# A change to a kernel

A Trainium2 kernel in raw Bass for eight cores. Each change is traced through the code before it is run; then its result is given, and at the end why.

## The inputs

From the reference program:

~~~python
kernel_name = 'mk_seq_preln_d1_jaxref_1024_4da2b6'
~~~

The reference program's inputs, by name, type and shape, before any split over the cores:

~~~text
L0_attn_hidden_states: float32 [8, 2048, 1024]
L0_attn_Wq: float32 [1024, 1024]
L0_attn_bq: float32 [1024]
L0_attn_Wk: float32 [1024, 1024]
L0_attn_bk: float32 [1024]
L0_attn_Wv: float32 [1024, 1024]
L0_attn_bv: float32 [1024]
L0_attn_Wo: float32 [1024, 1024]
L0_attn_bo: float32 [1024]
L0_ffn_wqkv: float32 [2, 1024, 1536]
L0_ffn_q_scale: float32 [2, 64]
L0_ffn_k_scale: float32 [2, 64]
L0_ffn_wo: float32 [2, 512, 1024]
L0_ffn_ln_g: float32 [2, 1024]
L0_ffn_ln_b: float32 [2, 1024]
L0_ffn_w1: float32 [2, 1024, 5460]
L0_ffn_b1: float32 [2, 5460]
L0_ffn_w2: float32 [2, 2730, 1024]
L0_ffn_b2: float32 [2, 1024]
~~~

## The kernel

This version passes the check below. Parts that the changes do not touch are left out, as marked.

~~~python
import contextlib
import numpy as np
import ml_dtypes
import concourse.bass as bass
import concourse.mybir as mybir
from concourse.bass_utils import run_bass_kernel_spmd
F32 = mybir.dt.float32
BF16 = mybir.dt.bfloat16
AF = mybir.ActivationFunctionType
ALU = mybir.AluOpType
AX = mybir.AxisListType
BF = ml_dtypes.bfloat16
N = 2048
DM = 1024
NT = 16
# ... lines 16 to 19 left out
def _outer_rope_tables():
# ... lines 21 to 25 left out
    cos = np.zeros((N, 64), np.float64)
    sin = np.zeros((N, 64), np.float64)
    for c, pos in enumerate((f_ids, h_ids, w_ids)):
# ... lines 29 to 31 left out
        cos[:, c * 20:(c + 1) * 20] = np.concatenate([np.cos(freq), np.cos(freq)], -1)
        sin[:, c * 20:(c + 1) * 20] = np.concatenate([np.sin(freq), np.sin(freq)], -1)
    cos[:, 60:] = 1.0
    sin[:, 60:] = 0.0
# ... lines 36 to 41 left out
    return cos, sin, R
def _inner_xpos_tables():
# ... lines 44 to 52 left out
    return (np.cos(freqs) * scale, np.sin(freqs) * scale,
            np.cos(freqs) / scale, np.sin(freqs) / scale)
# ... lines 55 to 65 left out
def host_constants():
    c = {}
    both = lambda a: np.ascontiguousarray(np.concatenate([a.T, a.T], 0))
    cosO, sinO, R_O = _outer_rope_tables()
    c["cosO"] = both(cosO).astype(BF)
    c["sinO"] = both(sinO).astype(BF)
# ... lines 72 to 81 left out
def host_weights(w):
# ... lines 83 to 94 left out
    o["bv_rep"] = np.ascontiguousarray(np.broadcast_to(first_heads_first(w["L0_attn_bv"]), (128, 1024)))
# ... lines 96 to 131 left out
class Sem:
    def __init__(self, handle, table, known):
        self.handle, self.table, self.known, self.count = handle, table, known, 0
    def up(self, *key, by=1):
        self.count += by
        self.table[key] = self.count
        return self.handle, by
    def at(self, *key):
        return self.handle, self.table[key] if self.known else 1
# ... lines 141 to 151 left out
def build_program(values, known):
# ... lines 153 to 157 left out
    dconst = {nm: nc.dram_tensor("c_" + nm, list(a.shape),
# ... lines 159 to 161 left out
    wshapes = {
        "wq_t": (8, 128, 1024), "wk_t": (8, 128, 1024), "wv_r": (8, 128, 1024),
        "wo_r": (8, 128, 1024), "par": (128, 160), "bv_rep": (128, 1024), "bo_rep": (128, 1024),
# ... lines 165 to 170 left out
    dw = {nm: nc.dram_tensor(nm, list(sh), F32, kind="ExternalInput").ap()
# ... lines 172 to 181 left out
    with stack:
# ... lines 183 to 204 left out
        va = SB("va", [128, NT, 8, 3, 64], BF16, outer)
# ... lines 206 to 210 left out
        cosO = SB("cosO", [128, N], BF16, outer); sinO = SB("sinO", [128, N], BF16, outer)
# ... lines 212 to 218 left out
        b_rep = SB("b_rep", [128, 1024], F32, outer)
# ... lines 220 to 239 left out
        inner = contextlib.ExitStack()
        xfT = SB("xfT", [128, DC, 2052], F32, inner)
        xb = SB("xb", [128, DC, 2052], BF16, inner)
        tab = contextlib.ExitStack()
        cq8 = SB("cq8", [128, N], BF16, tab); sq8 = SB("sq8", [128, N], BF16, tab)
        ckb = SB("ckb", [128, N], BF16, tab); skb = SB("skb", [128, N], BF16, tab)
        tab.close()
        w1 = [SB(f"w1_{i}", [128, 1024], BF16, inner) for i in range(5)]
        x2 = [SB(f"x2_{i}", [128, 512], BF16, inner) for i in (6, 7)]
        xc = [SB(f"xc{i}", [128, 512], F32, inner) for i in range(2)]
        att = contextlib.ExitStack()
        CAi = SB("CAi", [128, 512], F32, att); CBi = SB("CBi", [128, 512], F32, att)
        rdi = SB("rdi", [128, 512], F32, att)
        qri = [SB(f"qri{i}", [128, 512], BF16, att) for i in range(2)]
        wvi_st = contextlib.ExitStack()
        wvi = SB("wvi", [128, DC, 512], BF16, wvi_st)
        wvi_st.close()
        Ei = [SB(f"Ei{i}", [128, 2, 512], BF16, att) for i in range(4)]
        att.close()
        fin = contextlib.ExitStack()
        xr = [SB(f"xr{i}", [128, 1024], F32, fin) for i in range(4)]
        fin.close()
        hn = SB("hn", [128, DC, 1024], BF16, inner)
        vst = contextlib.ExitStack()
        last = contextlib.ExitStack()
        El = [SB(f"El{i}", [128, 2, 512], BF16, last) for i in range(4)]
        CAl = SB("CAl", [128, 512], F32, last); CBl = SB("CBl", [128, 512], F32, last)
        rdl = SB("rdl", [128, 512], F32, last)
        xc += [SB(f"xc{i}", [128, 512], F32, last) for i in (2, 3)]
        last.close()
        vi = SB("vi", [128, 4, NT, 3, 64], BF16, vst)
        cxi = SB("cxi", [128, 4, N], BF16, vst)
        more = contextlib.ExitStack()
        w1 += [SB(f"w1_{i}", [128, 1024], BF16, more) for i in (5, 6)]
        more.close()
        qi1 = SB("qi1", [128, N], BF16, vst)
        wst = contextlib.ExitStack()
        qi0 = SB("qi0", [128, N], BF16, wst); ki0 = SB("ki0", [128, N], BF16, wst)
        wst.close()
        woi = SB("woi", [128, 4, 1024], BF16, vst)
        more = contextlib.ExitStack()
        w1 += [SB("w1_7", [128, 1024], BF16, more)]
        more.close()
        ki1 = SB("ki1", [128, N], BF16, vst)
        wqi = [SB(f"wqi{i}", [128, 1024], BF16, vst) for i in range(3)]
        qi = (qi0, qi1); ki = (ki0, ki1)
        vst.close()
        h2 = SB("h2", [128, NU, 1024], BF16, inner)
        w2 = [SB(f"w2_{i}", [128, 11 * 128], BF16, inner) for i in range(5)]
        gg = [SB(f"gg{i}", [128, 512], BF16, inner) for i in range(2)]
        SB("pad3", [128, 1152], BF16, inner)
        rot_st = contextlib.ExitStack()
        sqi = [SB(f"sqi{i}", [128, 512], BF16, rot_st) for i in range(2)]
        u1 = [SB(f"u1_{i}", [128, 512], F32, rot_st) for i in range(2)]
        u2 = [SB(f"u2_{i}", [128, 512], F32, rot_st) for i in range(2)]
        rn = [SB(f"rn{i}", [128, 512], F32, rot_st) for i in range(2)]
        rot_st.close()
        mu = [SB(f"mu{i}", [128, 512], F32, inner) for i in range(2)]
        rs = [SB(f"rs{i}", [128, 512], F32, inner) for i in range(2)]
        x2 = [SB(f"x2_{i}", [128, 512], BF16, inner) for i in range(6)] + x2
        inner.close()
        XS = [ctxT.bitcast(F32)[:, i, :] for i in range(8)]
        HT = lambda c, t0, w: hT[:, c, t0:t0 + w]
        XB = lambda c, t0, w: xb[:, c, t0 + (c < 4):t0 + (c < 4) + w]
        XF = lambda c, t0, w: xfT[:, c, t0 + (c < 4):t0 + (c < 4) + w]
        cst = sem("const_loaded"); idl = sem("idb_loaded"); ini = sem("memset_done"); vones = sem("va_ones")
        x_ld = ring("x_loaded", 8)
        bst = sem("row_stats"); rlv = sem("row_lnvar"); rrs = sem("row_rstd"); h_rdy = sem("h_ready")
        h_tp = sem("h_transposed"); hT_ev = sem("hT_evicted")
        wv_ld = ring("wv_loaded", 8); v_mm = sem("v_mm"); v_ev = sem("v_evicted")
        bvr = sem("bv_loaded")
        def sp_x_tile(e, t):
            if t >= 8:
                e.wait_ge(*h_rdy.at(t - 8))
            e.dma_start(XS[t % 8], x_d[t * 128:(t + 1) * 128, :]).then_inc(*x_ld[t % 8].up(t, by=16))
        def sp_ln1(e):
            sp_x_tile(e, 0)
            e.dma_start(mats, dconst["mats"]).then_inc(*idl.up("idb", by=16))
            for t in (1, 2, 3):
                sp_x_tile(e, t)
# ... lines 320 to 341 stand in the diff
            for i in range(2):
                e.bn_stats(bns[:, t % 2, i * 6:(i + 1) * 6],
                           src[:, i * 512:(i + 1) * 512]).then_inc(*bst.up(ph, t, i))
            e.wait_ge(*bst.at(ph, t, 1))
            e.bn_aggr(bnm[:, t % 2, :], bns[:, t % 2, :]).then_inc(*bst.up(ph, t))
            e.wait_ge(*bst.at(ph, t))
            e.tensor_scalar(nmean[:, t % 2:t % 2 + 1], bnm[:, t % 2, 0:1], -1.0, None, ALU.mult,
                            ALU.bypass).then_inc(*bst.up(ph, t, "neg"))
        def act_row_rstd(e, ph, t):
            e.wait_ge(*bst.at(ph, t))
            e.activation(lnv[:, t % 2:t % 2 + 1], bnm[:, t % 2, 1:2], AF.Ln,
                         bias=eps5).then_inc(*rlv.up(ph, t))
            e.wait_ge(*rlv.at(ph, t))
            i = t % 2
            e.activation(rstd[:, i:i + 1], lnv[:, i:i + 1], AF.Exp, scale=-0.5).then_inc(*rrs.up(ph, t))
            e.wait_ge(*bst.at(ph, t, "neg"))
            e.wait_ge(*rrs.at(ph, t))
            e.activation(nmr[:, i:i + 1], rstd[:, i:i + 1], AF.Identity,
                         scale=nmean[:, i:i + 1]).then_inc(*rrs.up(ph, t, "mean"))
            e.wait_ge(*rrs.at(ph, t, "mean"))
        def dve_ln1(e):
            e.memset(ones, 1.0).then_inc(*ini.up("ones"))
# ... lines 364 to 370 stand in the diff
                s, r = divmod(t - 6, 4)
                for j in (2 * s, 2 * s + 1):
                    if r == 0 and 0 <= s < 4:
                        dve_qk_raw(e, 0, j)
                    elif r == 1 and 0 <= s < 4:
# ... lines 376 to 387 stand in the diff
            pairs = lambda a: a.rearrange("p (a d) -> p a d", a=8)
            e.tensor_tensor(va[:, t, :, 2 * h, :], pairs(BANK[n % 4]), pairs(b_rep[:, h * 512:(h + 1) * 512]),
                            ALU.add).then_inc(*v_ev.up(n))
        def act_ln1(e):
            e.wait_ge(*ini.at("ln125"))
            e.activation(lnv[:, 0:1], eps5, AF.Ln).then_inc(*rlv.up("tables"))
            e.wait_ge(*rlv.at("tables"))
            for t in range(NT + 1):
                if t < NT:
                    i = t % 2
                    act_row_rstd(e, 0, t)
                    if t >= 2:
                        e.wait_ge(*h_tp.at(t - 2))
                    e.activation(h1[i], XS[t % 8], AF.Identity, bias=nmr[:, i:i + 1],
                                 scale=rstd[:, i:i + 1]).then_inc(*h_rdy.up(t))
                if t >= 1:
                    e.wait_ge(*h_tp.at(t - 1))
                    e.copy(hT[:, :, (t - 1) * 128:t * 128],
                           TP1[(t - 1) % 2].rearrange("p (c n) -> p c n", c=DC)).then_inc(*hT_ev.up(t - 1))
# ... lines 407 to 418 stand in the diff
                if s == 1:
                    for g in (1, 2, 3):
                        pool_wqk(e, g)
                for j in (2 * s, 2 * s + 1):
                    pool_qk_sum(e, 0, j)
                for t in range(4 * s, 4 * s + 4):
                    e.memset(va[:, t, :, 1, :], 1.0).then_inc(*vones.up(t))
            vones.up("ones", by=0)
            for c in range(DC):
                if c == 0:
                    e.wait_ge(*v_mm.at(2 * NT - 1))
                e.dma_start(wvo[:, c, :], dw["wo_r"][c]).then_inc(*wo_ld.up(c, by=16))
        def pe_v(e, n):
            t, h = V_ORDER[n]
            e.wait_ge(*hT_ev.at(t))
            if n >= 4:
                e.wait_ge(*v_ev.at(n - 4))
            for c in range(DC):
                if t == 0 and c % 2 == 0:
                    e.wait_ge(*wv_ld[4 * h + c // 2].at("wv"))
                i = e.matmul(BANK[n % 4], HT(c, t * 128, 128), wvo[:, c, h * 512:(h + 1) * 512],
                             start=c == 0, stop=c == 7)
# ... lines 441 to 449 stand in the diff
                    e.wait_ge(*h_rdy.at(t))
                    if t >= 2:
                        e.wait_ge(*hT_ev.at(t - 2))
                    for c in range(DC):
# ... lines 454 to 469 stand in the diff
        bd_q = sem("bound_qk"); bd_p = sem("bound_prod"); bd_sw = sem("bound_swap")
        bd_m = sem("bound_max"); bd_l = sem("bound_ln"); bd_e = sem("bound_exp"); bd_n = sem("bound_neg")
        wo_ld = sem("wo_loaded")
        FLB = [FL[:, 0:512], FL[:, 512:1024]]
        def wqk_of(g):
            return wqk[(g - 1) % 3] if g else wqk0
        def pool_wqk(e, g):
            for i, nm in ((0, "wq_t"), (1, "wk_t")):
                if g >= 4:
                    e.wait_ge(*qk_mm.at(g - 3, 6 + i))
                e.dma_start(wqk_of(g)[:, i, :], dw[nm][g]).then_inc(*wqk_ld[i][g % 4].up(g, by=16))
        def pe_qk_proj(e, g, j, c0, c1):
            s, i = divmod(j, 2)
            if c0 == 0:
                if j < 2:
                    e.wait_ge(*wqk_ld[i][g % 4].at(g))
                if j >= 2:
                    e.wait_ge(*qk_max.at(g, j - 2))
                elif g >= 1:
                    e.wait_ge(*qk_max.at(g - 1, j + 6))
                    e.wait_ge(*bd_m.at(g - 1))
                if g == 0:
                    e.wait_ge(*hT_ev.at(4 * s + 3))
            for c in range(c0, c1):
                m = e.matmul(FLB[i], wqk_of(g)[:, i, c * 128:(c + 1) * 128], HT(c, s * 512, 512),
                             start=c == 0, stop=c == 7)
            if c1 == 8:
                m.then_inc(*qk_mm.up(g, j))
        def dve_qk_raw(e, g, j):
            s, i = divmod(j, 2)
            b = (bq_sb, bk_sb)[i][:, g:g + 1]
            e.wait_ge(*qk_mm.at(g, j))
            if g == 0 and j == 0:
                e.wait_ge(*cst.at("all"))
            e.tensor_scalar(qraw[i], FLB[i], b, None, ALU.add, ALU.bypass).then_inc(*qk_raw.up(g, j, 0))
            if j >= 2:
                e.wait_ge(*qk_out.at(g, j - 2))
            elif g >= 1:
                e.wait_ge(*qk_out.at(g - 1, j + 6))
            e.scalar_tensor_tensor(t1[i], FLB[i], b, cosO[:, s * 512:(s + 1) * 512], ALU.add,
                                   ALU.mult).then_inc(*qk_raw.up(g, j, 1))
        def pe_qk_rot(e, g, j):
            e.wait_ge(*qk_raw.at(g, j, 1))
            e.matmul(FLB[j % 2], R_OT, qraw[j % 2], start=True, stop=True).then_inc(*qk_rot.up(g, j))
        def dve_qk_sin(e, g, j):
            s, i = divmod(j, 2)
            e.wait_ge(*qk_rot.at(g, j))
            e.tensor_tensor(t2[i], FLB[i], sinO[:, s * 512:(s + 1) * 512],
                            ALU.mult).then_inc(*qk_sin.up(g, j))
        def pool_qk_square(e, g, j):
            i = j % 2
            e.wait_ge(*qk_raw.at(g, j, 0))
            if j >= 2:
                e.wait_ge(*qk_nrm.at(g, j - 2))
            elif g >= 1:
                e.wait_ge(*qk_nrm.at(g - 1, j + 6))
            e.tensor_tensor(sq[i], qraw[i], qraw[i], ALU.mult).then_inc(*qk_sq.up(g, j))
        def pool_qk_sum(e, g, j):
            s, i = divmod(j, 2)
            e.wait_ge(*qk_sin.at(g, j))
            if g >= 2 and j == 0:
                e.wait_ge(*sc_mm.at(g - 2, 63))
            e.tensor_tensor((qT, kT)[i][g % 2][:, s * 512:(s + 1) * 512], t1[i], t2[i],
                            ALU.add).then_inc(*qk_out.up(g, j))
        def pe_qk_norm(e, g, j):
            e.wait_ge(*qk_sin.at(g, j))
            e.wait_ge(*qk_sq.at(g, j))
            e.matmul(FLB[j % 2], hsum, sq[j % 2], start=True, stop=True).then_inc(*qk_nrm.up(g, j))
        def dve_qk_max(e, g, j):
            s, i = divmod(j, 2)
            e.wait_ge(*qk_nrm.at(g, j))
            if g >= 1 and j == 0:
                e.wait_ge(*bd_q.at(g - 1))
            e.tensor_reduce(qmax[:, 4 * i + s:4 * i + s + 1], FLB[i], AX.X,
                            ALU.max).then_inc(*qk_max.up(g, j))
        def dve_bound(e, g):
            e.wait_ge(*qk_max.at(g, 7))
            if g >= 1:
                e.wait_ge(*bd_p.at(g - 1))
            e.tensor_reduce(qk2, qmax.rearrange("p (i s) -> p i s", i=2), AX.X,
                            ALU.max).then_inc(*bd_q.up(g))
            e.wait_ge(*bd_q.at(g))
            if g >= 1:
                e.wait_ge(*bd_n.at(g - 1))
            e.tensor_tensor(pmax[:, 0:1], qk2[:, 0:1], qk2[:, 1:2], ALU.mult).then_inc(*bd_p.up(g))
            e.wait_ge(*bd_sw.at(g))
            e.tensor_tensor(pmax[:, 1:2], pmax[:, 0:1], FL[:, 0:1], ALU.max).then_inc(*bd_m.up(g))
            e.wait_ge(*bd_e.at(g))
            if g >= 2:
                e.wait_ge(*ex.at(g - 2, 63))
            e.tensor_scalar(negB[:, g % 2:g % 2 + 1], pmax[:, 3:4], -1.0, None, ALU.mult,
                            ALU.bypass).then_inc(*bd_n.up(g))
        def pe_bound(e, g):
            e.wait_ge(*bd_p.at(g))
            e.matmul(FL[:, 0:1], swap, pmax[:, 0:1], start=True, stop=True).then_inc(*bd_sw.up(g))
        def act_bound(e, g):
            e.wait_ge(*bd_m.at(g))
            e.activation(pmax[:, 2:3], pmax[:, 1:2], AF.Ln).then_inc(*bd_l.up(g))
            e.wait_ge(*bd_l.at(g))
            e.activation(pmax[:, 3:4], pmax[:, 2:3], AF.Exp, bias=ln125, scale=0.5).then_inc(*bd_e.up(g))
        sc_mm = sem("scores"); ex = sem("exp"); cx_mm = sem("ctx_mm"); cx_ev = sem("ctx_evicted")
        dn_a = sem("den_a_moved"); dn_b = sem("den_b_moved"); dn_r = sem("den_recip"); cx_out = sem("ctx_out")
        def pe_score(e, g, n):
            s, kc = divmod(n, 16)
            if g >= 1 or n >= 2:
                e.wait_ge(*ex.at(*(g, n - 2) if n >= 2 else (g - 1, n + 62)))
            if n == 0:
                e.wait_ge(*qk_out.at(g, 7))
            for h in range(2):
                p = slice(64 * h, 64 * h + 64)
                m = e.matmul(SC[n % 2][:, h * 512:(h + 1) * 512], kT[g % 2][p, kc * 128:(kc + 1) * 128],
                             qT[g % 2][p, s * 512:(s + 1) * 512], start=True, stop=True)
            m.then_inc(*sc_mm.up(g, n))
        def v_ones(v, t, g, h):
            return v[:, t, g, h:h + 2, :].rearrange("p a d -> p (a d)")
        def pe_ctx(e, g, n):
            s, kc = divmod(n, 16)
# ... lines 587 to 594 left out
        def pe_outer(e):
            e.wait_ge(*v_ev.at(2 * NT - 1))
            e.wait_ge(*vones.at("ones"))
            for g in range(DC):
                for n in range(64):
                    pe_score(e, g, n)
                    if g + 1 < DC:
# ... lines 602 to 609 left out
                        if n == 63:
                            pe_bound(e, g + 1)
# ... lines 612 to 632 left out
        def sp_den(e, g, s):
# ... lines 634 to 637 left out
            e.dma_start(lden[0:64, :], CA[64:128, :]).then_inc(*dn_a.up(g, s, by=16))
            e.wait_ge(*cx_ev.at(g, s, 1))
            e.dma_start(lden[64:128, :], CB[0:64, :]).then_inc(*dn_b.up(g, s, by=16))
# ... lines 641 to 657 left out
        def dve_outer(e):
            for g in range(DC):
# ... lines 660 to 674 left out
                if g + 1 < DC:
                    dve_bound(e, g + 1)
# ... lines 677 to 680 left out
        def pool_outer(e):
            for g in range(1, DC):
# ... lines 683 to 685 left out
                if g + 3 < DC:
                    pool_wqk(e, g + 3)
# ... lines 688 to 691 left out
        def sp_tables(e, l):
            for sb, nm in ((cq8, "cq8"), (sq8, "sq8"), (ckb, "ckb"), (skb, "skb")):
                e.dma_start(sb, dconst[nm]).then_inc(*tab_ld.up(l, by=16))
        XT = xt + [xt3]
        def sp_x_again(e, t):
# ... lines 697 to 699 left out
            e.dma_start(XT[t % 4], x_d[t * 128:(t + 1) * 128, :]).then_inc(*xo_ld[t % 4].up(t, by=16))
        def sp_oproj(e):
            e.wait_ge(*v_ev.at(2 * NT - 1))
            e.dma_start(b_rep, dw["bo_rep"]).then_inc(*bor.up("bo", by=16))
# ... lines 704 to 712 left out
            for t in range(NT):
                if 4 <= t + 3 < NT:
                    sp_x_again(e, t + 3)
                e.wait_ge(*x1.at(t, 1))
                e.dma_start(x1s_d[t * 128:(t + 1) * 128, :], XT[t % 4]).then_inc(*x1_st[t % 4].up(t, by=16))
        def pool_x_bo(e, t):
            e.wait_ge(*xo_ld[t % 4].at(t))
            e.tensor_tensor(XT[t % 4], XT[t % 4], b_rep, ALU.add).then_inc(*xbo.up(t))
        def pool_oproj(e):
# ... lines 722 to 731 left out
            for t in range(1, NT + 3):
                if 4 <= t < NT:
# ... lines 734 to 738 left out
        def pe_oproj(e):
            for t in range(NT + 2):
                if t < NT:
# ... lines 742 to 762 left out
        def dve_oproj(e):
            for t in range(NT):
# ... lines 765 to 772 left out
        def act_oproj(e):
            for t in range(NT + 2):
                if t < NT:
# ... lines 776 to 797 left out
        def dve_inner_bound(e):
            e.wait_ge(*cst.at("all"))
# ... lines 800 to 806 left out
            e.scalar_tensor_tensor(negBi, smax[:, 0:4:2], -8.0, smax[:, 1:4:2], ALU.mult,
                                   ALU.mult).then_inc(*nbi.up("all"))
        def pool_wvi(e, l):
            for c in range(DC):
                e.dma_start(wvi[:, c, :], dw["wv_i"][l, c]).then_inc(*wvi_ld.up(l, by=16))
        def pool_wqi(e, l, h):
# ... lines 813 to 816 left out
            e.dma_start(wqi[slot], dw["wqkv_qk"][l, 4 * i + p]).then_inc(*wqi_ld[slot].up(l, h, by=16))
        def pool_woi(e, l):
            e.wait_ge(*si_mm.at(l, 53))
            for p in range(4):
                e.dma_start(woi[:, p, :], dw["wo_i"][l, p]).then_inc(*woi_ld.up(l, by=16))
        def pe_vi(e, l, t):
            if l == 0:
                if t == 0:
                    e.wait_ge(*x1.at(NT - 1, 1))
# ... lines 826 to 847 left out
        def pe_qi_proj(e, l, p, j, c0, c1):
            s, i = divmod(j, 2)
            before = prev_pair(l, p, j)
            if c0 == 0:
                if j < 2:
                    e.wait_ge(*wqi_ld[(8 * l + j % 2 + 2 * p) % 3].at(l, 2 * p + i))
                    if p == 0:
                        e.wait_ge(*(w2_add.at(l - 1, 1, 7, 1) if l else xf_ev.at(NT - 1, 1)))
# ... lines 856 to 977 left out
        def pe_iscore(e, l, M):
# ... lines 979 to 981 left out
            else:
                e.wait_ge(*vi_evA.at(l, NT - 2))
                e.wait_ge(*vi_evB.at(l, NT - 1))
# ... lines 985 to 994 left out
        def act_iexp(e, l, M):
            p, m, s, parts, width = unit(M)
            if M == 0:
                e.wait_ge(*nbi.at("all"))
# ... lines 999 to 1002 left out
        def pool_mask(e, l, M):
# ... lines 1004 to 1008 left out
            for k, (w, b) in enumerate(blocks):
# ... lines 1010 to 1012 left out
            msk.up(l, M, by=0)
        def pe_ictx(e, l, M):
# ... lines 1015 to 1018 left out
            for k, (kc, q0, n, col, w) in enumerate(parts):
# ... lines 1020 to 1336 left out
        def pool_w1(e, l, ms, k):
# ... lines 1338 to 1345 left out
            src = dw["w1l_t"][l, 0] if u == NU - 1 else dw[("w1a_t", "w1g_t")[i]][l, u]
            e.dma_start(w1[w1_slot(ms, k)], src).then_inc(*w1_sem(ms, k).up("w1", l, ms, k, by=16))
        def pool_w2(e, l, ms, k):
# ... lines 1349 to 1357 left out
            e.dma_start(w2[slot], dw["w2_t"][l, gq][:, hb * 1408:(hb + 1) * 1408]).then_inc(
                *w2_ld[slot].up(l, ms, k, by=16))
# ... lines 1360 to 1437 left out
        def pe_ffn_out(e, l, ms):
            for gq in range(DC):
# ... lines 1440 to 1460 left out
                w2_mm.up(l, ms, gq, by=0)
# ... lines 1462 to 1505 left out
        def sp_final(e):
            e.wait_ge(*f_a.at(1, 1, NU - 1, 1))
            for t in range(NT + 2):
                if t < NT:
                    if t >= 4:
                        e.wait_ge(*o_st[t % 4].at(t - 4))
                    e.dma_start(xr[t % 4], x1s_d[t * 128:(t + 1) * 128, :]).then_inc(*xr_ld[t % 4].up(t, by=16))
                if t >= 2:
                    e.wait_ge(*f_o.at(t - 2, 1))
                    e.dma_start(out_d[(t - 2) * 128:(t - 1) * 128, :],
                                xr[(t - 2) % 4]).then_inc(*o_st[(t - 2) % 4].up(t - 2, by=16))
            for t in range(NT - 4, NT):
                e.wait_ge(*o_st[t % 4].at(t))
        def pe_final(e):
            for t in range(NT):
# ... lines 1521 to 1529 left out
        def dve_final(e):
            for t in range(NT):
# ... lines 1532 to 1620 left out
~~~

## The check

Each version is built for the chip and then run in the instruction-level simulator with its race detector on. The run must end, and the outputs must be finite and agree with the reference within bounds. A version can fail by a data race, a semaphore race, a deadlock, NaN or inf, wrong values, a read of memory that it has not written, or a refusal by the build. The simulator fills memory that was never written with NaN and refuses most reads of bytes that still belong to an earlier tile.

## Change 1, to the kernel above

~~~diff
--- before.py
+++ after.py
@@ -320,22 +320,22 @@
             e.wait_ge(*h_rdy.at(0))
             sp_x_tile(e, 4)
             e.dma_start(par, dw["par"]).then_inc(*cst.up("par", by=16))
+            e.dma_start(cosO, dconst["cosO"]).then_inc(*cst.up("cos", by=16))
             e.wait_ge(*h_rdy.at(1))
-            e.dma_start(b_rep, dw["bv_rep"]).then_inc(*bvr.up("bv", by=16))
+            sp_x_tile(e, 5)
+            e.dma_start(sinO, dconst["sinO"]).then_inc(*cst.up("sin", by=16))
             e.wait_ge(*h_rdy.at(2))
-            sp_x_tile(e, 5)
-            e.dma_start(cosO, dconst["cosO"]).then_inc(*cst.up("cos", by=16))
-            e.wait_ge(*h_rdy.at(3))
             sp_x_tile(e, 6)
-            e.dma_start(sinO, dconst["sinO"]).then_inc(*cst.up("sin", by=16))
-            sp_x_tile(e, 7)
             e.dma_start(matsf, dconst["matsf"]).then_inc(*cst.up("matsf", by=16))
             e.dma_start(qks, dw["qks_rep"]).then_inc(*cst.up("all", by=16))
+            e.wait_ge(*h_rdy.at(3))
+            sp_x_tile(e, 7)
             for t in range(8, NT):
                 sp_x_tile(e, t)
-        V_ORDER = ([(t, 0) for t in range(4)] + [(t, 1) for t in range(4)]
-                   + [(t, h) for t in range(4, NT) for h in range(2)])
-        V_STEP = {th: n for n, th in enumerate(V_ORDER)}
+                if t == 11:
+                    e.dma_start(b_rep, dw["bv_rep"]).then_inc(*bvr.up("bv", by=16))
+        V_ORDER = [(t, h) for t in range(NT) for h in range(2)]
+        V_LAG = 11
         def dve_row_stats(e, ph, t, src):
             if t >= 2:
                 e.wait_ge(*h_rdy.at(t - 2) if ph == 0 else h0_rdy.at(t - 2))
@@ -364,7 +364,7 @@
             e.memset(eps5, 1e-5).then_inc(*ini.up("eps5"))
             e.memset(eps18, 1e-18).then_inc(*ini.up("eps18"))
             e.memset(ln125, float(np.log(0.125))).then_inc(*ini.up("ln125"))
-            for t in range(NT + 5):
+            for t in range(NT + V_LAG + 2):
                 if t < NT:
                     e.wait_ge(*x_ld[t % 8].at(t))
                     dve_row_stats(e, 0, t, XS[t % 8])
@@ -376,12 +376,14 @@
                         dve_qk_sin(e, 0, j)
                     elif r == 2 and 0 <= s < 4:
                         dve_qk_max(e, 0, j)
-                if 5 <= t < NT + 5:
-                    if t == 5:
+                n = 2 * (t - V_LAG - 2)
+                if n >= 0:
+                    if n == 0:
                         e.wait_ge(*bvr.at("bv"))
-                    dve_v_evict(e, 2 * t - 10)
-                    dve_v_evict(e, 2 * t - 9)
-            dve_bound(e, 0)
+                    dve_v_evict(e, n)
+                    dve_v_evict(e, n + 1)
+                if t == NT + 6:
+                    dve_bound(e, 0)
         def dve_v_evict(e, n):
             t, h = V_ORDER[n]
             e.wait_ge(*v_mm.at(n))
@@ -407,12 +409,13 @@
             act_bound(e, 0)
         TP1 = [BANK[4].bitcast(BF16), BANK[5].bitcast(BF16)]
         def pool_ln1(e):
+            pool_wqk(e, 0)
+            e.wait_ge(*h_rdy.at(3))
             for h in range(2):
                 for c in range(0, DC, 2):
                     e.dma_start(wvo[:, c:c + 2, h * 512:(h + 1) * 512],
                                 dw["wv_r"][c:c + 2, :, h * 512:(h + 1) * 512].rearrange("c p n -> p c n")
                                 ).then_inc(*wv_ld[4 * h + c // 2].up("wv", by=16))
-            pool_wqk(e, 0)
             for s in range(4):
                 for j in (2 * s, 2 * s + 1):
                     pool_qk_square(e, 0, j)
@@ -441,9 +444,9 @@
             i.then_inc(*v_mm.up(n))
         def pe_ln1(e):
             e.wait_ge(*idl.at("idb"))
-            for t in range(NT + 4):
+            for t in range(NT + V_LAG):
                 s, r = divmod(t - 4, 4)
-                if r == 3 and s >= 0:
+                if r == 3 and 0 <= s < 4:
                     for j in (2 * s, 2 * s + 1):
                         pe_qk_norm(e, 0, j)
                 if t < NT:
@@ -454,16 +457,18 @@
                         i = e.transpose(TP1[t % 2][:, c * 128:(c + 1) * 128],
                                         h1[t % 2][:, c * 128:(c + 1) * 128], idb)
                     i.then_inc(*h_tp.up(t))
-                if 3 <= t < NT + 3:
-                    pe_v(e, 2 * t - 6)
-                    pe_v(e, 2 * t - 5)
+                if t == NT + 6:
+                    pe_bound(e, 0)
+                n = 2 * (t - V_LAG)
+                if n >= 0:
+                    pe_v(e, n)
+                    pe_v(e, n + 1)
                 if 0 <= s < 4:
                     for j in (2 * s, 2 * s + 1):
                         if r == 0:
                             pe_qk_proj(e, 0, j, 0, 8)
                         elif r == 1:
                             pe_qk_rot(e, 0, j)
-            pe_bound(e, 0)
         wqk_ld = [ring("wq_loaded", 4), ring("wk_loaded", 4)]
         qk_mm = sem("qk_mm"); qk_raw = sem("qk_raw"); qk_rot = sem("qk_rot"); qk_sin = sem("qk_sin")
         qk_sq = sem("qk_squared"); qk_nrm = sem("qk_norm"); qk_max = sem("qk_max"); qk_out = sem("qk_out")
~~~

### Trace

1. Hunks in diff order.
 - SP prologue: reorders `sp_x_tile(5..7)`, `cosO`, `sinO`, `matsf`, `qks`. `b_rep` (`bvr`) moves to after x tile 11.
 - `V_ORDER` becomes (0,0),(0,1),(1,0)…; `V_STEP` goes, `V_LAG = 11` comes.
 - `dve_ln1`: range 29, evictions from trip 13, `dve_bound(e, 0)` inside trip 22.
 - `pool_ln1`: `pool_wqk(e, 0)` first, then a wait on `h_rdy(3)`, then the `wvo` loads.
 - `pe_ln1`: range 27, norm guard `0 <= s < 4`, `pe_v` from trip 11, `pe_bound(e, 0)` inside trip 22 before `pe_v`.

2. SP order: can SP block what its own waits need? x0 to x3 are issued without a wait. After `h_rdy(0)` come x4, `par`, `cosO`; after `h_rdy(1)` x5 and `sinO`; after `h_rdy(2)` x6, `matsf`, `qks`; after `h_rdy(3)` x7. Each `h_rdy(t)` needs x_t, its DVE statistics and, for t >= 2, `h_tp(t-2)`. PE trips 0 to 3 hold only transposes, since s is -1 there and `r == 3 and 0 <= s < 4` skips trip 3. They need `h_rdy(t)` and `hT_ev(t-2)`, produced by ACT's trips t and t-1. So `h_rdy(3)` arrives and SP goes on. x8 waits `h_rdy(0)`, x11 `h_rdy(3)`, x15 `h_rdy(7)`.

3. Constants: does `cst.at("all")` still cover `cosO`, `sinO` and `matsf`? The increments are still par, cos, sin, matsf, all, each by 16, so the awaited value is the sum of every increment. The Trainium skill's DMA page warns that when DMAs share a semaphore an intermediate count does not prove which landed; here the wait is for the full total, so all have landed. DVE takes it in `dve_qk_raw` at g = 0, j = 0, before `cosO` is read and, in queue order, before `sinO`. PE's read of `swap` follows `bd_p`, which DVE posts after that wait. Waits on intermediate `cst` keys, if any, would be in lines left out; the relative order of the increments did not change.

4. `b_rep`: is it written before trip 13's eviction, and can that wait block? `if n == 0: e.wait_ge(*bvr.at("bv"))` stands before `dve_v_evict(e, 0)`. The load sits behind x11, which needs only `h_rdy(3)`. The later load of `bo_rep` waits `v_ev.at(2 * NT - 1)`, and index 31 is still the last eviction. Ordered on both sides.

5. Pool: does the new `h_rdy(3)` wait hold up something `h_rdy(3)` needs? Step 2 needs nothing from Pool. `wqk0` DMAs now precede the wait, with no g >= 4 wait, and earlier they had no semaphore wait in front either, so no new overlap of their destination arises. PE's `pe_qk_proj` at trip 4 waits `wqk_ld`. `wvo` is loaded after `h_rdy(3)`; its first reader is `pe_v` at trip 11.

6. Does the new `V_ORDER` keep the weight waits? `pe_v` waits `wv_ld[4 * h + c // 2]` only for t == 0. n = 0 is (0,0), which takes semaphores 0 to 3; n = 1 is (0,1), which takes 4 to 7. Every later step on PE comes after both, so both halves are covered. The overwrite with `wo_r` waits `v_mm.at(31)`, the last step at PE trip 26; Pool's later DMAs sit behind that wait.

7. Counts: PE trip 11 gives n = 0, 1; trip 26 gives n = 30, 31; range 27 stops there. DVE trip 13 gives 0, 1 and trip 28 gives 30, 31; range 29 stops there. All 32 are produced and evicted once, and h and t come from the same `V_ORDER[n]` on both engines.

8. Do PE and DVE block each other in the early QK pipeline? PE trip 4 runs proj j = 0, 1, waiting `hT_ev(3)`; ACT gives it in its trip 4, needing x4 and `h_tp(3)`. DVE trip 6 raw waits that proj. PE trip 5 rot waits DVE 6 raw, whose statistics need x6 and `h_rdy(4)`, available since PE's transposes 0 to 5 came first. DVE 7 sin needs PE 5; PE 7 norm needs DVE 7 and Pool's squares; DVE 8 max needs PE 7; PE 8 proj needs DVE 8.

9. Middle trips with `pe_v` added. PE 13: transpose needs `h_rdy(13)`, from DVE 13 statistics; `pe_v(4)` needs `v_ev(0)`, DVE 13, which needs `v_mm(0)` of PE 11. Then rot waits DVE 14 raw, which waits PE 12's proj. PE 14: `pe_v(6)` needs `v_ev(2)`, DVE 14, needing PE 12. DVE 15 sin needs PE 13 rot and then evicts 4, 5 from PE 13. PE 15 norm needs DVE 15 sin; `pe_v(8)` needs `v_ev(4)`, also DVE 15. PE 16 `pe_v(10)` needs DVE 16, which runs max on PE 15's norm. PE 19 norm needs DVE 19 sin on PE 17's rot. Every edge points to an earlier position, so no cycle appears.

10. Trip 22: does moving the bound make a cycle? DVE's last max, s = 3 and r = 2, is trip 20, so `qk_max(0,7)` precedes `dve_bound`. DVE 22 first evicts 18, 19, which PE made at trip 20, then posts `bd_p(0)` and waits `bd_sw`. PE reaches trip 22 after `pe_v(21)`, needing `v_ev(17)` from DVE 21. It then runs `pe_bound`, waiting `bd_p`, before `pe_v(22)`. DVE's `bd_m` releases `act_bound`, which stands after ACT's loop; ACT's last copy needs `h_tp(15)`, PE 15. `bd_e` returns to DVE. PE's `pe_v(22)` needs `v_ev(18)`, already evicted before the bound. `pe_v(24)` at PE 23 needs `v_ev(20)`, DVE 23, after the bound ends. No cycle.

11. PSUM at the bound: can PE write FL while DVE reads it? `bd_p` follows both of FL's last max reads in DVE's dependence, and DVE reads `FL[:, 0:1]` only after `bd_sw`. No other FL write comes before `bd_m.at(g - 1)` in the next proj. The V steps use `BANK[n % 4]`, and reuse waits `v_ev(n - 4)`; neighbouring n use other banks, so the PSUM page's bank-and-quadrant collision is avoided. TP1 is on banks 4 and 5.

12. After the prologue: something might have relied on `dve_bound(0)` coming after all evictions. `pe_outer` itself opens with `v_ev.at(2 * NT - 1)` and `vones`, so scores, and ACT's exps behind `sc_mm`, follow every eviction. The `va` ones use slot 1, evictions slots 0 and 2.

13. `V_STEP` has no reader in any printed line; a use in left-out lines cannot be judged. `V_LAG` is bound before the closures run. Growth in memory is none.

14. Weighing: the riskiest new ordering is the bound inside trip 22; `pe_bound` standing before `pe_v(22)` on PE, and DVE's evictions 18 and 19 needing only PE's trip 20, close it. The riskiest access is the late `b_rep` load, closed by the `n == 0` wait on `bvr`. No fault is found in printed lines; the forecast is that the version passes.

Verdict before the run: it passes the check (chance of passing: 90 in 100).

### Result

The version passed the check.

## Why change 1 passed

A near version deadlocked:

~~~text
DeadlockException: Deadlock detected!
simulate(): machine quiescent with 5 timeline(s) still parked — deadlock:
  Core 0: DVE waits for PE, PE waits for DVE.
  Core 0: DVE is stuck at I-13823 (EventSemaphore, just before kernel.py:562): bound_swap (Sem147) is 0 and must be >= 1. PE I-590 (Matmult, kernel.py:570) would add 1, but comes 20 instructions after I-570, where PE is stuck; 7 more instructions would add to it.
  Core 0: PE is stuck at I-570 (EventSemaphore, just before kernel.py:443): v_evicted (Sem127) is 20 and must be >= 21. DVE I-13828 (TensorTensor, kernel.py:392) would add 1, but comes 5 instructions after I-13823, where DVE is stuck; 11 more instructions would add to it.
[cut]
~~~

From that version to this one:

~~~diff
--- before.py
+++ after.py
@@ -324,7 +324,9 @@
             e.wait_ge(*h_rdy.at(1))
             sp_x_tile(e, 5)
-            e.dma_start(sinO, dconst["sinO"]).then_inc(*cst.up("tables", by=16))
+            e.dma_start(sinO, dconst["sinO"]).then_inc(*cst.up("sin", by=16))
             e.wait_ge(*h_rdy.at(2))
             sp_x_tile(e, 6)
+            e.dma_start(matsf, dconst["matsf"]).then_inc(*cst.up("matsf", by=16))
+            e.dma_start(qks, dw["qks_rep"]).then_inc(*cst.up("all", by=16))
             e.wait_ge(*h_rdy.at(3))
             sp_x_tile(e, 7)
@@ -333,9 +335,6 @@
                 if t == 11:
                     e.dma_start(b_rep, dw["bv_rep"]).then_inc(*bvr.up("bv", by=16))
-            e.dma_start(matsf, dconst["matsf"]).then_inc(*cst.up("matsf", by=16))
-            e.dma_start(qks, dw["qks_rep"]).then_inc(*cst.up("all", by=16))
         V_ORDER = [(t, h) for t in range(NT) for h in range(2)]
         V_LAG = 11
-        V_STEP = {th: n for n, th in enumerate(V_ORDER)}
         def dve_row_stats(e, ph, t, src):
             if t >= 2:
@@ -459,4 +458,6 @@
                                         h1[t % 2][:, c * 128:(c + 1) * 128], idb)
                     i.then_inc(*h_tp.up(t))
+                if t == NT + 6:
+                    pe_bound(e, 0)
                 n = 2 * (t - V_LAG)
                 if n >= 0:
@@ -469,6 +470,4 @@
                         elif r == 1:
                             pe_qk_rot(e, 0, j)
-                if t == NT + 7:
-                    pe_bound(e, 0)
         wqk_ld = [ring("wq_loaded", 4), ring("wk_loaded", 4)]
         qk_mm = sem("qk_mm"); qk_raw = sem("qk_raw"); qk_rot = sem("qk_rot"); qk_sin = sem("qk_sin")
@@ -507,5 +506,5 @@
             e.wait_ge(*qk_mm.at(g, j))
             if g == 0 and j == 0:
-                e.wait_ge(*cst.at("tables"))
+                e.wait_ge(*cst.at("all"))
             e.tensor_scalar(qraw[i], FLB[i], b, None, ALU.add, ALU.bypass).then_inc(*qk_raw.up(g, j, 0))
             if j >= 2:
~~~

The easiest place to break is the handshake of PE and DVE in the bound. DVE runs `dve_bound(e, 0)` at trip 22 (`NT + 6`), after evicting n = 18 and 19, and parks on `e.wait_ge(*bd_sw.at(g))`. Only PE's `pe_bound` raises that count. DVE evicts n = 20 at trip 23, so until `bound_swap` arrives `v_evicted` stays at 20.

PE must therefore reach `pe_bound(e, 0)` before any V step that needs the 21st eviction. `if t == NT + 6:` in `pe_ln1` does this: it stands ahead of `pe_v(22)`, which needs only `v_ev(18)`, done before DVE's bound. PE's wait on `bd_p` is met, since DVE's evictions 18 and 19 need only PE's trip 20.

The near version called `pe_bound` under `if t == NT + 7:`, after that trip's V steps. There `pe_v(24)` waits `v_ev.at(20)`, which is count 21. The message names exactly this pair: DVE at I-13823 on `bound_swap` 0, PE at I-570 on `v_evicted` 20 needing 21, each producer behind the other's wait. The rule comes from the code and the message: each engine passes its waits in its own program order. The deadlock would also stop a chip; not run there.

The trace in hindsight. The forecast was right. Step 10 decided it: DVE 22 evicts 18 and 19 before the bound, and `pe_v(24)` needs `v_ev(20)`, which DVE gives only at trip 23. That count is the one the near version hung on. Step 11 rested partly on left-out lines: the definitions of `FL` and `BANK`, hence their bank overlap, are not printed. Step 13's doubt about another reader of `V_STEP`, and step 3's about other `cst` keys, are settled for this build by the pass. The pass proves nothing on PSUM timing on a chip.

To carry over. When a two-engine handshake moves into a software-pipelined loop, compare its position on each engine with the waits next to it. The reply must be issued before any step needing work that the partner does only after the handshake.
